# A change to a kernel

A Trainium2 kernel in raw Bass. Each change is traced through the code before it is run; then its result is given, and at the end why.

## The inputs

From the reference program:

~~~python
kernel_name = 'mk_conv_preact_d1_conv_nchw256_61aab5'
_drawn_inputs = setup_inputs
def setup_inputs(seed: int = 0):
    np.random.seed(seed)
    _w = jnp.asarray
    def _rec_inputs():
        import jax
        import jax.numpy as jnp
        _gk = jax.random.key(seed)
        x = -0.0002928 + 1 * jax.random.normal(jax.random.fold_in(_gk, 1), (4, 256, 64, 64), jnp.float32)
        return x
    x = _rec_inputs()
    def _L0_conv_setup():
        import jax, jax.numpy as jnp
        import numpy as np
        B, C, H, W = (4, 256, 64, 64)
        CQ = C // 4
        key = jax.random.key(seed)
        k1, k2, k3, k4, k5 = jax.random.split(key, 5)
        x = jax.random.normal(k1, (B, C, H, W), dtype=jnp.float32)
        Wq = jax.random.normal(k2, (CQ, C), dtype=jnp.float32) * (1.0 / np.sqrt(C))
        Wk = jax.random.normal(k3, (CQ, C), dtype=jnp.float32) * (1.0 / np.sqrt(C))
        Wv = jax.random.normal(k4, (C, C), dtype=jnp.float32) * (1.0 / np.sqrt(C))
        gamma = jax.random.normal(k5, (1,), dtype=jnp.float32)
        return {'x': x, 'Wq': Wq, 'Wk': Wk, 'Wv': Wv, 'gamma': gamma}
    _L0_conv_all = _L0_conv_setup()
    _L0_conv_in = {k: v for k, v in _L0_conv_all.items() if k in ('Wq', 'Wk', 'Wv', 'gamma', )}
    del _L0_conv_all
    return {
        "x": x,
        "L0_conv_Wq": _L0_conv_in["Wq"],
        "L0_conv_Wk": _L0_conv_in["Wk"],
        "L0_conv_Wv": _L0_conv_in["Wv"],
        "L0_conv_gamma": _L0_conv_in["gamma"],
    }
def setup_inputs(seed=0):
    import zlib
    import numpy as np
    out = dict(_drawn_inputs(seed))
    spreads = {}
    factors = {}
    for name, (base, spread) in spreads.items():
        noise = np.random.default_rng([zlib.crc32(name.encode()), seed]).standard_normal(out[name].shape)
        drawn = base * np.exp(spread * noise) if base else spread * noise
        out[name] = jnp.asarray(drawn.astype(out[name].dtype))
    for name, factor in factors.items():
        out[name] = (out[name] * factor).astype(out[name].dtype)
    return out
~~~

## The kernel

This version passes the check below. Parts that the changes do not touch are left out, as marked.

~~~python
import concourse.bass as bass
from concourse import mybir
from contextlib import ExitStack
def groupnorm_attention(nc, x, wqT, wkT, wvT, gamma, out):
    f32, f16, i32 = mybir.dt.float32, mybir.dt.float16, mybir.dt.int32
    ALU, ACT, AX = mybir.AluOpType, mybir.ActivationFunctionType, mybir.AxisListType
    BATCH, C, N = x.shape
    P = 128
    H = C // P
    CQ = wqT.shape[1]
    M = 256
    CPB = N // M
    K = BATCH * CPB
    T = N // P
    GT = 4
    G = T // GT
    GW = GT * M
    MB2 = M // P
    RING = 4
    FGW = 512
    NFG = N // FGW
    NPC = 4
    PC = N // NPC
    VW = 528
    VL0 = 264
    GN = 8
    NG = 32 // GN
    QP = 32
    NQ = P // QP
    NB = M // QP
    CONSTS = 3 + 1 + 2 * NQ - 1
    EPS = 1e-5
    SHIFT = 8.0
    RSQRT_GUESS = 0x5F3759DF
    COEF = 23
    SUB_LEAD = 4
    EXP_LEAD = 3
    FG_FIRST = CPB - 3
    OB = 3
    STAT_FIRST = 1
    COEFS_AT = 5
    NORM_FIRST = 7
    assert 2 * CQ == P and C == H * P and G == NFG == 8 and MB2 == 2 and CPB == 16
    MID, END = 0, 1
    FG_AT = {place: i for i, place in enumerate(
        [(FG_FIRST, g, END) for g in range(7)] + [(FG_FIRST + 1, 0, END)])}
    V_AT = {place: i for i, place in enumerate([(CPB - 1, g, END) for g in range(7)])}
    V_LATE = {place: len(V_AT) + i for i, place in enumerate(
        [(0, 0, END), (0, 1, MID), (0, 1, END), (0, 2, END), (0, 3, MID), (0, 3, END), (0, 4, END),
         (0, 5, MID), (0, 5, END)])}
    NV = 2 * G
    SCORES_AT = {1: 12, 2: 14, 4: 16, 5: 18, 6: 20, 7: 22}
    SCORES_AT.update({n: n + 2 * G for n in range(G, (K - 2) * G, 2)})
    assert len(FG_AT) == NFG and len(V_AT) + len(V_LATE) == NV
    xv = x.rearrange("b (h p) n -> b p h n", p=P)
    ov = out.rearrange("b (h p) n -> b p h n", p=P)
    with ExitStack() as ctx:
        def sb(name, shape, dt):
            return ctx.enter_context(nc.sbuf_tensor(name, shape, dt))
        def sem(name):
            return ctx.enter_context(nc.semaphore(name))
        F1 = sb("F1", [P, N], f16)
        GG = sb("GG", [P, 2, N], f16)
        G1, GL = GG[:, 0, :], GG[:, 1, :]
        V = sb("V", [P, T * VW], f16)
        XH = sb("XH", [P, H, N], f16)
        XL = sb("XL", [P, H, N], f16)
# ... lines 68 to 73 left out
        SC = sb("SC", [P, 2 * T * M], f32)
        x0 = SC[:, T * M:2 * T * M].rearrange("p (h n) -> p h n", h=H)
        wqk = SC[:, 0:H * (P + CQ)].rearrange("p (h q) -> p h q", h=H)
        wv = SC[:, H * (P + CQ):H * (P + CQ + C)].rearrange("p (h v) -> p h v", h=H)
        PH = sb("PH", [P, RING, GW], f16)
        PL = sb("PL", [P, RING, GW], f16)
        OSB = sb("OSB", [P, MB2, C], f32)
        OT = sb("OT", [P, H, MB2, NQ, QP], f32)
        ATT = sb("ATT", [P, H, MB2, NQ, QP], f32)
        RES = sb("RES", [P, 2, H, M], f32)
        xin = sb("xin", [P, H, PC], f32)
        xres = sb("xres", [P, H, M], f32)
        XM = sb("XM", [P, GW], f32)
        MT = sb("MT", [P, GW], f32)
# ... lines 88 to 92 left out
        stats = sb("stats", [P, H, NPC * 2, 6], f32)
# ... lines 94 to 102 left out
        nmean = sb("nmean", [P, 32], f32)
        nrstd = sb("nrstd", [P, 32], f32)
        rscale = sb("rscale", [P, 2, H], f32)
        rbias = sb("rbias", [P, 2, H], f32)
        O = ctx.enter_context(nc.psum_tensor("O", [P, OB, 512], f32))
        S = ctx.enter_context(nc.psum_tensor("S", [P, 2, GW], f32))
        MB = ctx.enter_context(nc.psum_tensor("MB", [P, 512], f32))
# ... lines 110 to 114 left out
        shared0 = MB[:, M + 192:M + 192 + NQ * NB]
        x0n = S[:, 0, :].rearrange("p (i n) -> p i n", i=2)
        x1n = xin[:, 0, :].rearrange("p (i n) -> p i n", i=2)
        w_in = sem("w_in")
        x0_in = [sem(f"x0_in{i}") for i in range(NFG)]
        xin_in = sem("xin_in")
        xres_in = sem("xres_in")
        out_stored = [sem("out_stored0"), sem("out_stored1")]
# ... lines 123 to 129 left out
        coefs_ready = sem("coefs_ready")
        res_coefs = sem("res_coefs")
        x0n_ready = sem("x0n_ready")
        x1n_ready = sem("x1n_ready")
# ... lines 134 to 138 left out
        fg_done = sem("fg_done")
# ... lines 140 to 143 left out
        v_done = sem("v_done")
        s_ready = sem("s_ready")
        s_stored = sem("s_stored")
# ... lines 147 to 151 left out
        mxc_ready = sem("mxc_ready")
        mb_ready = sem("mb_ready")
        sub_ready = sem("sub_ready")
        exp_done = sem("exp_done")
        pl_ready = sem("pl_ready")
        weighed = sem("weighed")
        rden_ready = sem("rden_ready")
        osb_ready = sem("osb_ready")
        ot_ready = sem("ot_ready")
# ... lines 161 to 166 left out
        def sc(s):
            k, g = divmod(s, G)
            first = (k % 2) * T * M + g * GW
            return SC[:, first:first + GW]
        def piece(p):
            return slice(p * PC, (p + 1) * PC)
        def unit(u):
            return slice(u % NFG * FGW, (u % NFG + 1) * FGW)
        def first_bank(i):
            return O[:, i % 5, :] if i % 5 < OB else S[:, 1, (i % 5 - OB) * 512:(i % 5 - OB + 1) * 512]
        def halves(u):
            top, bottom = slice(0, CQ), slice(CQ, P)
            return (bottom, top) if u % 2 else (top, bottom)
        def bank(k, m):
            return O[:, (MB2 * k + m) % OB, :]
        def spare(k):
            return O[:, (MB2 * k + 2) % OB, :]
# ... lines 184 to 190 left out
        def next_fg(k, g, at):
            b, j = divmod(k, CPB)
            if (j, g, at) in FG_AT and b + 1 < BATCH:
                return (b + 1) * NFG + FG_AT[j, g, at]
            return None
        @block.sync
        def _(sp):
            for u in range(NFG):
                sp.dma_start(x0[:, :, unit(u)], xv[0, :, :, unit(u)]).then_inc(x0_in[u], 16)
            sp.dma_start(wqk[:, :, 0:CQ], wqT.rearrange("(h p) q -> p h q", p=P)).then_inc(w_in, 16)
            sp.dma_start(wqk[:, :, CQ:P], wkT.rearrange("(h p) q -> p h q", p=P)).then_inc(w_in, 16)
            sp.dma_start(wqk[:, :, P:P + CQ], wqT.rearrange("(h p) q -> p h q", p=P)).then_inc(w_in, 16)
            sp.dma_start(wv[:, :, :], wvT.rearrange("(h p) v -> p h v", p=P)).then_inc(w_in, 16)
            sp.dma_start(gam[:, :], gamma).then_inc(w_in, 16)
            def residual_input(k):
                b, j = divmod(k, CPB)
                sp.dma_start(xres[:, :, :], xv[b, :, :, j * M:(j + 1) * M]).then_inc(xres_in, 16)
            def store(k):
                b, j = divmod(k, CPB)
                if k == K - 1:
                    sp.wait_ge(last_ready, 1)
                else:
                    sp.wait_ge(out_ready, k + 1)
                sp.dma_start(ov[b, :, :, j * M:(j + 1) * M], RES[:, k % 2, :, :]).then_inc(out_stored[k % 2], 16)
            def regroup(k):
                sp.wait_ge(osb_turned, k + 1)
                if k > 0:
                    sp.wait_ge(out_ready, k)
                for q in range(NQ):
                    for i in range(NQ):
                        sp.dma_start(ATT[q * QP:(q + 1) * QP, :, :, i, :],
                                     OT[i * QP:(i + 1) * QP, :, :, q, :]).then_inc(att_in[q], 16)
            def load(b, p):
                sp.dma_start(xin[:, :, :], xv[b, :, :, piece(p)]).then_inc(xin_in, 16)
            def move_f(u):
                f, g = halves(u)
                sp.wait_ge(fg_done, u + 1)
                sp.dma_start(F1[f, unit(u)], G1[f, unit(u)]).then_inc(f_in[u % NFG], 16)
                sp.dma_start(F1[g, unit(u)], GL[f, unit(u)]).then_inc(f_in[u % NFG], 16)
            def double_g(u):
                f, g = halves(u)
                sp.wait_ge(f_in[u % NFG], 32 * (u // NFG + 1))
                sp.dma_start(GG[f, :, unit(u)], GG[g, :, unit(u)]).then_inc(g_in[u % NFG], 16)
            residual_input(0)
            for u in range(NFG):
# ... lines 236 to 239 left out
            for k in range(K):
                b, j = divmod(k, CPB)
                if k > 0:
                    regroup(k - 1)
                    if j == FG_FIRST + 1 and b + 1 < BATCH:
                        move_f((b + 2) * NFG - 1)
                        double_g((b + 2) * NFG - 1)
                    store(k - 1)
                if k + 1 < K:
                    sp.wait_ge(res_ready, k + 1)
                    residual_input(k + 1)
                if b + 1 < BATCH:
# ... lines 252 to 260 left out
                    if j == STAT_FIRST + NPC - 1:
                        sp.wait_ge(xin_read, (b + 1) * NPC)
                        load(b + 1, 0)
                    elif 0 < p < NPC:
                        sp.wait_ge(xl_ready[1], NFG * (b + 1) + 2 * p)
                        load(b + 1, p)
                    if j == FG_FIRST:
                        for u in range((b + 1) * NFG, (b + 2) * NFG - 1):
                            move_f(u)
                            double_g(u)
            store(K - 1)
            for parity in range(2):
                sp.wait_ge(out_stored[parity], 16 * K // 2)
        @block.gpsimd
        def _(pool):
            pool.memset(V[:, :].rearrange("p (t w) -> p t w", w=VW)[:, :, C:C + 1], 1.0).then_inc(consts, 1)
            pool.memset(ident[:, :], 0.0).then_inc(consts, 1)
            pool.wait_ge(consts, 2)
# ... lines 279 to 281 left out
            for i, shift in enumerate(range(QP - P, P, QP)):
                pool.wait_ge(consts, 4 + i)
                pool.affine_select(out=alike[:, :], in_=alike[:, :], compare_op=ALU.not_equal, fill=1.0,
                                   base=shift, pattern=[[-1, P]], channel_multiplier=1).then_inc(consts, 1)
            pool.wait_ge(w_hi, 1)
            pool.tensor_tensor(wqkl[:, :, :], wqk[:, :, :], wqkh[:, :, :], ALU.subtract).then_inc(w_split, 1)
            pool.tensor_tensor(wvl[:, :, :], wv[:, :, :], wvh[:, :, :], ALU.subtract).then_inc(w_split, 1)
            pool.wait_ge(coefs_ready, 1)
            for u in range(NFG):
                if u >= 2:
                    pool.wait_ge(xl_ready[1], u - 1)
                pool.tensor_scalar(x1n[:, u % 2, :], x0[:, 1, unit(u)], nmean[:, 1:2], nrstd[:, 1:2],
                                   ALU.subtract, ALU.mult).then_inc(x1n_ready, 1)
                pool.wait_ge(x1n_ready, u + 1)
                pool.wait_ge(xh_ready, H * u + 2)
                pool.tensor_tensor(XL[:, 1, unit(u)], x1n[:, u % 2, :], XH[:, 1, unit(u)],
                                   ALU.subtract).then_inc(xl_ready[1], 1)
            def low_weights(s):
                pool.wait_ge(exp_done, s + 1)
                pool.tensor_tensor(PL[:, s % RING, :], sc(s), PH[:, s % RING, :], ALU.subtract).then_inc(pl_ready, 1)
            def residual(k):
# ... lines 303 to 318 left out
            def low_input(b, p):
                for h in range(H):
                    pool.wait_ge(xh_ready, H * NFG + H * (NPC * (b - 1) + p) + h + 1)
                    pool.tensor_tensor(XL[:, h, piece(p)], xin[:, h, :], XH[:, h, piece(p)],
                                       ALU.subtract).then_inc(xl_ready[h], 2)
            for s in range(EXP_LEAD):
                low_weights(s)
            for n in range(K * G):
                k, g = divmod(n, G)
# ... lines 328 to 337 left out
        def _(pe):
            mm = nc.tensor.matmul
            def project_fg(u, o):
                b, i = divmod(u, NFG)
                w = slice(i % 2 * CQ, i % 2 * CQ + P)
                if b == 0:
                    pe.wait_ge(xh_ready, H * i + 2)
                else:
                    for h in range(H):
                        pe.wait_ge(xl_ready[h], b * NFG + i + 1)
                for h in range(H):
                    mm(o, wqkh[:, h, w], XH[:, h, unit(i)], start=h == 0, stop=False)
                    mm(o, wqkl[:, h, w], XH[:, h, unit(i)], start=False, stop=False)
                for h in range(H):
                    if b == 0:
                        pe.wait_ge(xl_ready[h], i + 1)
                    m = mm(o, wqkh[:, h, w], XL[:, h, unit(i)], start=False, stop=h == H - 1)
                m.then_inc(fg_ready, 1)
            def project_v(u, bank):
                for i in range(2):
                    t = u % NV * 2 + i
                    o = bank[:, i * C:(i + 1) * C]
                    for h in range(H):
                        xh, xl = XH[:, h, t * P:(t + 1) * P], XL[:, h, t * P:(t + 1) * P]
                        mm(o, xh, wvh[:, h, :], start=h == 0, stop=False)
                        mm(o, xh, wvl[:, h, :], start=False, stop=False)
                        m = mm(o, xl, wvh[:, h, :], start=False, stop=h == H - 1)
                m.then_inc(v_ready, 1)
            def scores(q):
                k, g = divmod(q, G)
                cols = slice((k % CPB) * M, (k % CPB + 1) * M)
                def rows(a, i):
                    t = (g + a) * GT + i
                    return slice(t * P, (t + 1) * P)
                def to(a, i):
                    return S[:, a, i * M:(i + 1) * M]
                for a in range(2):
                    if q > 0:
                        pe.wait_ge(s_maxed, q)
                        pe.wait_ge(s_stored, q - 1 + a)
                    for i in (0, 2):
                        mm(to(a, i), F1[:, rows(a, i)], G1[:, cols], start=True, stop=False)
                for i in (0, 2, 1, 3):
                    for a, half in enumerate((slice(0, CQ), slice(CQ, P))):
                        mm(to(a, i), F1[half, rows(a, i)], GL[half, cols], start=i % 2 == 1, stop=i % 2 == 0)
                for a in range(2):
                    for i in (1, 3):
                        m = mm(to(a, i), F1[:, rows(a, i)], G1[:, cols], start=False, stop=True)
                    m.then_inc(s_ready, 1)
            def weigh(n, m):
                k, g = divmod(n, G)
                o = bank(k, m)
                for i in range(GT):
                    t = g * GT + i
                    vh = V[:, t * VW:t * VW + C + 1]
                    vl = V[:, t * VW + VL0:t * VW + VL0 + C]
                    cols = slice(i * M + m * P, i * M + (m + 1) * P)
                    mm(o[:, 0:C + 1], PH[:, n % RING, cols], vh, start=t == 0, stop=False)
                    mm(o[:, 0:C], PH[:, n % RING, cols], vl, start=False, stop=False)
                    w = mm(o[:, 0:C + 1], PL[:, n % RING, cols], vh, start=False, stop=t == T - 1)
                if m == MB2 - 1:
                    w.then_inc(weighed, 1)
            def share_maxima(c, o):
                pe.wait_ge(mxs_ready, c + 1)
                mm(o[:, 0:NQ * NB], alike[:, :], mxs[:, :, :].rearrange("p i j -> p (i j)"),
                   start=True, stop=True).then_inc(mx_shared, 1)
            def turn_output(k):
                pe.wait_ge(osb_ready, MB2 * (k + 1))
                for h in range(H):
                    for m in range(MB2):
                        r = nc.tensor.transpose(spare(k)[:, h * M + m * P:h * M + (m + 1) * P],
                                                OSB[:, m, h * P:(h + 1) * P], ident[:, :])
                r.then_inc(ot_ready, 1)
            pe.wait_ge(consts, CONSTS)
            pe.wait_ge(w_split, 2)
            for u in range(NFG):
                if u >= 3:
                    pe.wait_ge(v_done, u - 2)
                project_fg(u, first_bank(2 * u))
                if u >= 2:
                    pe.wait_ge(fg_done, u - 1)
                project_v(u, first_bank(2 * u + 1))
            def later_v(u):
                if u == NFG:
                    pe.wait_ge(fg_done, NFG - 1)
                else:
                    pe.wait_ge(v_done, max(u - 2, NFG))
                project_v(u, O[:, u % OB, :])
            later_v(NFG)
            pe.wait_ge(xl_ready[0], NFG)
            pe.wait_ge(fg_done, NFG)
            pe.wait_ge(v_done, NFG - 1)
            for i in range(G // 2):
                pe.wait_ge(f_in[2 * i], 32)
                pe.wait_ge(f_in[2 * i + 1], 32)
                if i == 0:
                    pe.wait_ge(g_in[0], 16)
                scores(2 * i)
                later_v(NFG + 1 + i)
            later_v(NFG + 5)
            scores(G)
            later_v(NFG + 6)
            share_maxima(0, shared0)
            later_v(NFG + 7)
            scores(G + 2)
            def extra(k, g, at):
                u = next_fg(k, g, at)
                if u is not None:
                    pe.wait_ge(osb_ready, MB2 * k)
                    pe.wait_ge(fg_done, u)
                    project_fg(u, spare(k))
                u = next_v(k, g, at)
                if u is not None:
                    pe.wait_ge(osb_ready, MB2 * k)
                    pe.wait_ge(v_done, u)
                    project_v(u, spare(k))
            for n in range(K * G):
                k, g = divmod(n, G)
                b, j = divmod(k, CPB)
                q = SCORES_AT.get(n)
                if g == 4 and k + 1 < K:
                    pe.wait_ge(mxc_ready, k + 2)
                if q is not None:
                    nb, i = divmod(q // G, CPB)
# ... lines 462 to 464 left out
                    if q % G == 0 and i % 2 == 0:
                        pe.wait_ge(g_in[i // 2], 16 * (nb + 1))
                    scores(q)
                pe.wait_ge(pl_ready, n + 1)
                if g == 0:
                    if j == FG_FIRST + 1 and b + 1 < BATCH:
                        pe.wait_ge(fg_done, (b + 1) * NFG + 7)
                    if j == FG_FIRST + 2 and b + 1 < BATCH:
                        pe.wait_ge(fg_done, (b + 2) * NFG)
                if j == 0:
                    pe.wait_ge(v_done, b * NV + max(2 * g + 2, len(V_AT)) if b else NV)
                if g == 0 and j == 1:
                    pe.wait_ge(v_done, (b + 1) * NV)
                weigh(n, 0)
                extra(k, g, MID)
                if g == 3 and k + 1 < K:
                    read = min(n + 2 * G + 1, K * G) if k > 0 else 2 * G
                    pe.wait_ge(s_stored, read)
                    pe.wait_ge(s_maxed, read)
                    share_maxima(k + 1, S[:, 0, :])
                if g == 0 and k > 0:
                    pe.wait_ge(osb_ready, MB2 * (k - 1) + 1)
                weigh(n, 1)
                extra(k, g, END)
            turn_output(K - 1)
        @block.scalar
        def _(act):
            def store(q):
                act.wait_ge(s_ready, q + 1)
                if q % 2 == 1:
                    act.wait_ge(s_maxed, q)
                if q >= 2 * G:
                    act.wait_ge(pl_ready, q - 2 * G + 1)
                nc.scalar.activation(sc(q), S[:, q % 2, :], ACT.Copy).then_inc(s_stored, 1)
            def exps(s):
                act.wait_ge(sub_ready, s + 1)
                if s >= RING:
                    act.wait_ge(weighed, s - RING + 1)
                nc.scalar.activation(PH[:, s % RING, :], sc(s), ACT.Exp, bias=SHIFT)
                nc.scalar.activation(sc(s), sc(s), ACT.Exp, bias=SHIFT).then_inc(exp_done, 1)
            def round_fg(u, o):
                act.wait_ge(fg_ready, u + 1)
                nc.scalar.copy(G1[:, unit(u)], o).then_inc(fg_hi, 1)
            def round_v(u, o):
                first = u % NV * 2 * VW
                vh = V[:, first:first + 2 * VW].rearrange("p (t w) -> p t w", w=VW)[:, :, 0:C]
                act.wait_ge(v_ready, u + 1)
                nc.scalar.copy(vh, o.rearrange("p (t c) -> p t c", c=C)).then_inc(v_hi, 1)
            def extra(k, g, at):
                u = next_fg(k, g, at)
                if u is not None:
                    round_fg(u, spare(k))
                u = next_v(k, g, at)
                if u is not None:
                    round_v(u, spare(k))
# ... lines 520 to 523 left out
            for u in range(NFG + 2):
                if u < NFG:
                    for h in range(H):
                        nc.scalar.activation(XH[:, h, unit(u)], x0[:, h, unit(u)], ACT.Identity,
                                             bias=rbias[:, 0, h:h + 1], scale=nrstd[:, h:h + 1]).then_inc(xh_ready, 1)
                if u >= 2:
                    round_fg(u - 2, first_bank(2 * (u - 2)))
                    round_v(u - 2, first_bank(2 * (u - 2) + 1))
            def later_v(u):
                round_v(u, O[:, u % OB, :])
            later_v(NFG)
            act.wait_ge(w_split, 2)
            for i in range(G // 2):
                store(2 * i)
                store(2 * i + 1)
                later_v(NFG + 1 + i)
            later_v(NFG + 5)
            for h in range(H):
                act.wait_ge(xl_ready[h], NFG)
            store(G)
            store(G + 1)
            later_v(NFG + 6)
            later_v(NFG + 7)
            exps(0)
            store(G + 2)
            store(G + 3)
            for s in range(1, EXP_LEAD):
                exps(s)
            for n in range(K * G):
                k, g = divmod(n, G)
                b, j = divmod(k, CPB)
                if n + EXP_LEAD < K * G:
                    exps(n + EXP_LEAD)
                q = SCORES_AT.get(n)
                if q is not None:
                    store(q)
                    store(q + 1)
                extra(k, g, MID)
                extra(k, g, END)
                if g in (4, 6) and b + 1 < BATCH and NORM_FIRST <= j < NORM_FIRST + NPC:
                    p, h = j - NORM_FIRST, g // 2 - 2
                    act.wait_ge(xn_ready, H * (b * NPC + p) + h + 1)
                    nc.scalar.copy(XH[:, h, piece(p)], xin[:, h, :]).then_inc(xh_ready, 1)
        @block.vector
        def _(dve):
# ... lines 569 to 571 left out
                def step(ins):
                    done[0] += 1
                    ins.then_inc(coef_step, 1)
                    dve.wait_ge(coef_step, done[0])
                return step
            def group_means(n):
                step = stepper(n, 0)
                for h in range(H):
                    last = ve.bn_aggr(mv[:, h, :], stats[:, h, :, :].rearrange("p a b -> p (a b)"))
                step(last)
                ve.tensor_copy(cm[:, 0:H], mv[:, :, 0])
                step(ve.tensor_copy(cv[:, 0:H], mv[:, :, 1]))
                flat = "p a b -> p (a b)"
                ve.transpose(tm[:, :, :].rearrange(flat), cm[:, :])
                step(ve.transpose(tv[:, :, :].rearrange(flat), cv[:, :]))
                step(ve.tensor_reduce(gmean, tm[:, :, :], axis=AX.X, op=ALU.add))
                step(ve.tensor_scalar(gmean, gmean, 1.0 / GN, None, ALU.mult))
# ... lines 589 to 598 left out
            def newton(step):
                step(ve.tensor_tensor(gt[:, :], gvar[:, :], gr, ALU.mult))
                step(ve.scalar_tensor_tensor(gt[:, :], gt[:, :], -0.5, gr, ALU.mult, ALU.mult))
                step(ve.scalar_tensor_tensor(gr, gt[:, :], 1.5, gr, ALU.add, ALU.mult))
# ... lines 603 to 609 left out
            def finish_roots(n):
                step = stepper(n, 16)
                newton(step)
                newton(step)
# ... lines 614 to 623 left out
            def normalise(buf, h):
                return ve.tensor_scalar(buf, buf, nmean[:, h:h + 1], nrstd[:, h:h + 1], ALU.subtract, ALU.mult)
            def maximum(q):
                c, g = divmod(q, G)
                scores = S[:, q % 2, :]
                dve.wait_ge(s_ready, q + 1)
                if g == 0:
                    return
                if g == 1:
                    dve.wait_ge(s_stored, q)
                    if c > 0:
                        dve.wait_ge(mx_turned, c)
                    ve.tensor_tensor(XM[:, :], scores, sc(q - 1), ALU.max).then_inc(s_maxed, 2)
                    return
                if q % 2 == 0:
                    dve.wait_ge(s_stored, q + 1)
                dve.wait_ge(s_maxed, q + 1 if q % 2 == 0 else q - 1)
                ve.tensor_tensor(XM[:, :], scores, XM[:, :], ALU.max).then_inc(s_maxed, 1)
            def turn_maxima(c):
                dve.wait_ge(s_maxed, G * (c + 1))
                if c > 0:
                    dve.wait_ge(mxq_ready, c)
                ve.transpose(MT[:, :], XM[:, :]).then_inc(mx_turned, 1)
            def quadrant_maxima(c):
                dve.wait_ge(mx_turned, c + 1)
                ve.tensor_reduce(mxq, MT[:, :].rearrange("p (i j n) -> p j i n", i=GT, j=NB), axis=AX.XY,
                                 op=ALU.max).then_inc(mxq_ready, 1)
                dve.wait_ge(mxq_ready, c + 1)
                if c == 0:
                    dve.wait_ge(places, 2)
                else:
                    dve.wait_ge(mx_shared, c)
                ve.tensor_tensor(mxs[:, :, :], place[:, :, :], mxq.unsqueeze(1).to_broadcast([P, NQ, NB]),
                                 ALU.mult).then_inc(mxs_ready, 1)
            def column_maxima(c, o):
                dve.wait_ge(mx_shared, c + 1)
                if c > 0:
                    dve.wait_ge(mb_ready, c)
                ve.tensor_reduce(mxc[:, :], o[:, 0:NQ * NB].rearrange("p (i j) -> p j i", i=NQ), axis=AX.X,
                                 op=ALU.max).then_inc(mxc_ready, 1)
            def spread_maxima(c):
                dve.wait_ge(mxc_ready, c + 1)
                if c > 0:
                    dve.wait_ge(sub_ready, c * G)
                ve.transpose(MB[:, 0:M], mxc[:, :].unsqueeze(2).to_broadcast([P, NB, QP])).then_inc(mb_ready, 1)
            def subtract(s):
                k = s // G
                dve.wait_ge(mb_ready, k + 1)
                dve.wait_ge(s_stored, s + 1)
                tile = sc(s).rearrange("p (i m) -> p i m", i=GT)
                ve.tensor_tensor(tile, tile, MB[:, 0:M].unsqueeze(1).to_broadcast([P, GT, M]),
                                 ALU.subtract).then_inc(sub_ready, 1)
            def low_fg(u, o):
                dve.wait_ge(fg_hi, u + 1)
                ve.tensor_tensor(GL[:, unit(u)], o, G1[:, unit(u)], ALU.subtract).then_inc(fg_done, 1)
            def low_v(u, o):
                first = u % NV * 2 * VW
                group = V[:, first:first + 2 * VW].rearrange("p (t w) -> p t w", w=VW)
                dve.wait_ge(v_hi, u + 1)
                ve.tensor_tensor(group[:, :, VL0:VL0 + C], o.rearrange("p (t c) -> p t c", c=C),
                                 group[:, :, 0:C], ALU.subtract).then_inc(v_done, 1)
            def extra(k, g, at):
                u = next_fg(k, g, at)
                if u is not None:
                    low_fg(u, spare(k))
                u = next_v(k, g, at)
                if u is not None:
                    low_v(u, spare(k))
            def divide(k):
                dve.wait_ge(weighed, (k + 1) * G)
                for m in range(MB2):
                    r = ve.reciprocal(rden[:, m:m + 1], bank(k, m)[:, C:C + 1])
                r.then_inc(rden_ready, 1)
# ... lines 697 to 703 left out
            def turn_blocks(k):
                dve.wait_ge(osb_ready, MB2 * (k + 1))
                if k > 0:
                    for q in range(NQ):
                        dve.wait_ge(att_in[q], 16 * NQ * k)
                ve.transpose(OT[:, :, :, :, :].rearrange("p h m q n -> p h m (q n)"),
                             OSB[:, :, :].rearrange("p m (h c) -> p h m c", h=H)).then_inc(osb_turned, 1)
            def add_residual(k):
                dve.wait_ge(res_ready, k + 1)
                dve.wait_ge(ot_ready, 1)
                ve.tensor_tensor(RES[:, k % 2, :, :], spare(k).rearrange("p (h m) -> p h m", h=H),
                                 RES[:, k % 2, :, :], ALU.add).then_inc(last_ready, 1)
            ve.memset(place[:, :, :], 0.0).then_inc(places, 1)
            dve.wait_ge(places, 1)
            for i in range(NQ):
                last = ve.memset(place[i * QP:(i + 1) * QP, i, :], 1.0)
            last.then_inc(places, 1)
            ve.memset(cm[:, :], 0.0)
            ve.memset(cv[:, :], 1.0)
            for u in range(NFG):
                dve.wait_ge(x0_in[u], 16)
                for h in range(H):
                    last = ve.bn_stats(stats[:, h, u, :], x0[:, h, unit(u)])
            last.then_inc(x0_measured, 1)
            dve.wait_ge(x0_measured, 1)
            group_means(0)
# ... lines 730 to 739 left out
            for u in range(NFG + 2):
                if u < NFG:
# ... lines 742 to 745 left out
                    ve.tensor_tensor(XL[:, 0, unit(u)], x0n[:, u % 2, :], XH[:, 0, unit(u)],
                                     ALU.subtract).then_inc(xl_ready[0], 1)
                if u >= 2:
                    low_fg(u - 2, first_bank(2 * (u - 2)))
                    low_v(u - 2, first_bank(2 * (u - 2) + 1))
            def later_v(u):
                low_v(u, O[:, u % OB, :])
            later_v(NFG)
            for i in range(G // 2):
                maximum(2 * i + 1)
                maximum(2 * i)
                if i < G // 2 - 1:
                    later_v(NFG + 1 + i)
            turn_maxima(0)
            quadrant_maxima(0)
            later_v(NFG + 4)
            later_v(NFG + 5)
            column_maxima(0, shared0)
            spread_maxima(0)
            subtract(0)
            maximum(G + 1)
            maximum(G)
            later_v(NFG + 6)
            subtract(1)
            later_v(NFG + 7)
            maximum(G + 3)
            maximum(G + 2)
            for s in range(2, SUB_LEAD):
                subtract(s)
            for n in range(K * G):
                k, g = divmod(n, G)
                b, j = divmod(k, CPB)
# ... lines 778 to 780 left out
                q = SCORES_AT.get(n)
                if q is not None:
                    maximum(q + 1)
                if n + SUB_LEAD < K * G:
                    subtract(n + SUB_LEAD)
                if q is not None:
                    maximum(q)
                if n == 2:
                    turn_maxima(1)
                    quadrant_maxima(1)
                if g == 7 and k + 2 < K:
                    turn_maxima(k + 2)
                if g == 1 and k > 0:
                    turn_blocks(k - 1)
                if g == 1 and 0 < k < K - 1:
                    quadrant_maxima(k + 1)
                if g == 3 and k + 1 < K:
                    column_maxima(k + 1, S[:, 0, :])
                    spread_maxima(k + 1)
                extra(k, g, MID)
# ... lines 801 to 829 left out
def kernel(**inputs):
# ... lines 831 to 844 left out
    args = [nc.dram_tensor(n, a.shape, f32, kind="ExternalInput").ap() for n, a in arrays.items()]
    out = nc.dram_tensor("out", (b, c, hh * ww), f32, kind="ExternalOutput").ap()
# ... lines 847 to 850 left out
~~~

## The check

Each version is built for the chip and then run in the instruction-level simulator with its race detector on. The run must end, and the outputs must be finite and agree with the reference within bounds. A version can fail by a data race, a semaphore race, a deadlock, NaN or inf, wrong values, a read of memory that it has not written, or a refusal by the build. The simulator fills memory that was never written with NaN and refuses most reads of bytes that still belong to an earlier tile. The race detector takes semaphore waits and drains, with what follows from them, as order. Queue order serves between TensorE's matmuls and transposes, except in the row-tile case below; on another engine it does not order a compute instruction's write after an earlier compute instruction's read, whatever the distance. It also counts as data races, when nothing orders them, two engines on one PSUM bank and 32-partition quadrant, reads included; two matmuls from different row tiles of one tiling mode into one bank and quadrant; and two Pool instructions in which different Q7 cores both read or both write the same 16 partitions, the cores being counted from each operand's start partition. A wait on an engine's compute instruction covers its earlier compute instructions. Most reads of SBUF or PSUM bytes last written under another tensor's name are refused, padding included.

## Change 1, to the kernel above

~~~diff
--- before.py
+++ after.py
@@ -35,7 +35,7 @@
     COEF = 23
     SUB_LEAD = 4
     EXP_LEAD = 3
-    FG_FIRST = CPB - 3
+    FG_FIRST = CPB - 4
     OB = 3
     STAT_FIRST = 1
     COEFS_AT = 5
@@ -43,7 +43,7 @@
     assert 2 * CQ == P and C == H * P and G == NFG == 8 and MB2 == 2 and CPB == 16
     MID, END = 0, 1
     FG_AT = {place: i for i, place in enumerate(
-        [(FG_FIRST, g, END) for g in range(7)] + [(FG_FIRST + 1, 0, END)])}
+        [(FG_FIRST, g, END) for g in range(7)] + [(FG_FIRST + 1, 7, END)])}
     V_AT = {place: i for i, place in enumerate([(CPB - 1, g, END) for g in range(7)])}
     V_LATE = {place: len(V_AT) + i for i, place in enumerate(
         [(0, 0, END), (0, 1, MID), (0, 1, END), (0, 2, END), (0, 3, MID), (0, 3, END), (0, 4, END),
@@ -51,6 +51,10 @@
     NV = 2 * G
     SCORES_AT = {1: 12, 2: 14, 4: 16, 5: 18, 6: 20, 7: 22}
     SCORES_AT.update({n: n + 2 * G for n in range(G, (K - 2) * G, 2)})
+    FIRST_SUB = [(3,), (4, 5), (), (), (8,), (9,), (10,), (11,)]
+    FIRST_EXP = [(), (3,), (4,), (5,), (6,), (7,), (8,), (9, 10)]
+    X0_PIECES = [slice(0, 1024), slice(1024, 2048), slice(2048, 3072), slice(3072, 3584), slice(3584, 4096)]
+    VU = NFG - 1
     assert len(FG_AT) == NFG and len(V_AT) + len(V_LATE) == NV
     xv = x.rearrange("b (h p) n -> b p h n", p=P)
     ov = out.rearrange("b (h p) n -> b p h n", p=P)
@@ -116,7 +120,7 @@
         x0n = S[:, 0, :].rearrange("p (i n) -> p i n", i=2)
         x1n = xin[:, 0, :].rearrange("p (i n) -> p i n", i=2)
         w_in = sem("w_in")
-        x0_in = [sem(f"x0_in{i}") for i in range(NFG)]
+        x0_in = [sem(f"x0_in{i}") for i in range(len(X0_PIECES))]
         xin_in = sem("xin_in")
         xres_in = sem("xres_in")
         out_stored = [sem("out_stored0"), sem("out_stored1")]
@@ -154,6 +158,9 @@
         sub_ready = sem("sub_ready")
         exp_done = sem("exp_done")
         pl_ready = sem("pl_ready")
+        sub_first = sem("sub_first")
+        exp_first = sem("exp_first")
+        pl_first = sem("pl_first")
         weighed = sem("weighed")
         rden_ready = sem("rden_ready")
         osb_ready = sem("osb_ready")
@@ -173,7 +180,13 @@
         def unit(u):
             return slice(u % NFG * FGW, (u % NFG + 1) * FGW)
         def first_bank(i):
-            return O[:, i % 5, :] if i % 5 < OB else S[:, 1, (i % 5 - OB) * 512:(i % 5 - OB + 1) * 512]
+            return O[:, i % 5 - 2, :] if i % 5 >= 2 else S[:, 1, i % 5 * 512:(i % 5 + 1) * 512]
+        def first_fg(u):
+            return first_bank(max(2 * u - 1, 0))
+        def first_v(u):
+            return first_bank(2 * u + 2) if u < VU else O[:, (u + 2) % OB, :]
+        FIRST = slice(0, GW // 2)
+        REST = slice(GW // 2, GW)
         def halves(u):
             top, bottom = slice(0, CQ), slice(CQ, P)
             return (bottom, top) if u % 2 else (top, bottom)
@@ -195,8 +208,8 @@
             return None
         @block.sync
         def _(sp):
-            for u in range(NFG):
-                sp.dma_start(x0[:, :, unit(u)], xv[0, :, :, unit(u)]).then_inc(x0_in[u], 16)
+            for i, cols in enumerate(X0_PIECES):
+                sp.dma_start(x0[:, :, cols], xv[0, :, :, cols]).then_inc(x0_in[i], 16)
             sp.dma_start(wqk[:, :, 0:CQ], wqT.rearrange("(h p) q -> p h q", p=P)).then_inc(w_in, 16)
             sp.dma_start(wqk[:, :, CQ:P], wkT.rearrange("(h p) q -> p h q", p=P)).then_inc(w_in, 16)
             sp.dma_start(wqk[:, :, P:P + CQ], wqT.rearrange("(h p) q -> p h q", p=P)).then_inc(w_in, 16)
@@ -223,8 +236,11 @@
             def load(b, p):
                 sp.dma_start(xin[:, :, :], xv[b, :, :, piece(p)]).then_inc(xin_in, 16)
             def move_f(u):
+                b, i = divmod(u, NFG)
                 f, g = halves(u)
                 sp.wait_ge(fg_done, u + 1)
+                if b > 0:
+                    sp.wait_ge(s_ready, (b * CPB - 1) * G + i // 2 * 2 + 2)
                 sp.dma_start(F1[f, unit(u)], G1[f, unit(u)]).then_inc(f_in[u % NFG], 16)
                 sp.dma_start(F1[g, unit(u)], GL[f, unit(u)]).then_inc(f_in[u % NFG], 16)
             def double_g(u):
@@ -242,8 +258,14 @@
                 if k > 0:
                     regroup(k - 1)
                     if j == FG_FIRST + 1 and b + 1 < BATCH:
-                        move_f((b + 2) * NFG - 1)
-                        double_g((b + 2) * NFG - 1)
+                        for u in range(0, 6, 2):
+                            move_f((b + 1) * NFG + u)
+                            move_f((b + 1) * NFG + u + 1)
+                            if u > 0:
+                                double_g((b + 1) * NFG + u - 2)
+                                double_g((b + 1) * NFG + u - 1)
+                    if j == FG_FIRST + 2 and b + 1 < BATCH:
+                        move_f((b + 1) * NFG + 7)
                     store(k - 1)
                 if k + 1 < K:
                     sp.wait_ge(res_ready, k + 1)
@@ -264,10 +286,12 @@
                     elif 0 < p < NPC:
                         sp.wait_ge(xl_ready[1], NFG * (b + 1) + 2 * p)
                         load(b + 1, p)
-                    if j == FG_FIRST:
-                        for u in range((b + 1) * NFG, (b + 2) * NFG - 1):
-                            move_f(u)
-                            double_g(u)
+                    if j == FG_FIRST + 1:
+                        move_f((b + 1) * NFG + 6)
+                        for u in range(4, 7):
+                            double_g((b + 1) * NFG + u)
+                    if j == FG_FIRST + 2:
+                        double_g((b + 1) * NFG + 7)
             store(K - 1)
             for parity in range(2):
                 sp.wait_ge(out_stored[parity], 16 * K // 2)
@@ -286,12 +310,12 @@
             pool.wait_ge(w_hi, 1)
             pool.tensor_tensor(wqkl[:, :, :], wqk[:, :, :], wqkh[:, :, :], ALU.subtract).then_inc(w_split, 1)
             pool.tensor_tensor(wvl[:, :, :], wv[:, :, :], wvh[:, :, :], ALU.subtract).then_inc(w_split, 1)
-            pool.wait_ge(coefs_ready, 1)
+            pool.wait_ge(res_coefs, 1)
             for u in range(NFG):
                 if u >= 2:
                     pool.wait_ge(xl_ready[1], u - 1)
-                pool.tensor_scalar(x1n[:, u % 2, :], x0[:, 1, unit(u)], nmean[:, 1:2], nrstd[:, 1:2],
-                                   ALU.subtract, ALU.mult).then_inc(x1n_ready, 1)
+                pool.tensor_scalar(x1n[:, u % 2, :], x0[:, 1, unit(u)], nrstd[:, 1:2], rbias[:, 0, 1:2],
+                                   ALU.mult, ALU.add).then_inc(x1n_ready, 1)
                 pool.wait_ge(x1n_ready, u + 1)
                 pool.wait_ge(xh_ready, H * u + 2)
                 pool.tensor_tensor(XL[:, 1, unit(u)], x1n[:, u % 2, :], XH[:, 1, unit(u)],
@@ -321,7 +345,11 @@
                     pool.wait_ge(xh_ready, H * NFG + H * (NPC * (b - 1) + p) + h + 1)
                     pool.tensor_tensor(XL[:, h, piece(p)], xin[:, h, :], XH[:, h, piece(p)],
                                        ALU.subtract).then_inc(xl_ready[h], 2)
-            for s in range(EXP_LEAD):
+            pool.wait_ge(exp_first, 1)
+            pool.tensor_tensor(PL[:, 0, FIRST], sc(0)[:, FIRST], PH[:, 0, FIRST], ALU.subtract).then_inc(pl_first, 1)
+            pool.wait_ge(exp_done, 1)
+            pool.tensor_tensor(PL[:, 0, REST], sc(0)[:, REST], PH[:, 0, REST], ALU.subtract).then_inc(pl_ready, 1)
+            for s in range(1, EXP_LEAD):
                 low_weights(s)
             for n in range(K * G):
                 k, g = divmod(n, G)
@@ -384,10 +412,10 @@
                     for i in (1, 3):
                         m = mm(to(a, i), F1[:, rows(a, i)], G1[:, cols], start=False, stop=True)
                     m.then_inc(s_ready, 1)
-            def weigh(n, m):
+            def weigh(n, m, tiles=range(GT)):
                 k, g = divmod(n, G)
                 o = bank(k, m)
-                for i in range(GT):
+                for i in tiles:
                     t = g * GT + i
                     vh = V[:, t * VW:t * VW + C + 1]
                     vl = V[:, t * VW + VL0:t * VW + VL0 + C]
@@ -395,7 +423,7 @@
                     mm(o[:, 0:C + 1], PH[:, n % RING, cols], vh, start=t == 0, stop=False)
                     mm(o[:, 0:C], PH[:, n % RING, cols], vl, start=False, stop=False)
                     w = mm(o[:, 0:C + 1], PL[:, n % RING, cols], vh, start=False, stop=t == T - 1)
-                if m == MB2 - 1:
+                if m == MB2 - 1 and GT - 1 in tiles:
                     w.then_inc(weighed, 1)
             def share_maxima(c, o):
                 pe.wait_ge(mxs_ready, c + 1)
@@ -411,34 +439,34 @@
             pe.wait_ge(consts, CONSTS)
             pe.wait_ge(w_split, 2)
             for u in range(NFG):
-                if u >= 3:
-                    pe.wait_ge(v_done, u - 2)
-                project_fg(u, first_bank(2 * u))
-                if u >= 2:
-                    pe.wait_ge(fg_done, u - 1)
-                project_v(u, first_bank(2 * u + 1))
+                if u == 3:
+                    pe.wait_ge(fg_done, 1)
+                if u > 3:
+                    pe.wait_ge(v_done, u - 3)
+                project_fg(u, first_fg(u))
+                if u > 0:
+                    if u > 2:
+                        pe.wait_ge(fg_done, u - 1)
+                    project_v(u - 1, first_v(u - 1))
             def later_v(u):
-                if u == NFG:
-                    pe.wait_ge(fg_done, NFG - 1)
-                else:
-                    pe.wait_ge(v_done, max(u - 2, NFG))
-                project_v(u, O[:, u % OB, :])
-            later_v(NFG)
+                pe.wait_ge(v_done, max(u - 2, VU - 1))
+                if u == VU + 1:
+                    pe.wait_ge(fg_done, NFG)
+                project_v(u, first_v(u))
             pe.wait_ge(xl_ready[0], NFG)
-            pe.wait_ge(fg_done, NFG)
-            pe.wait_ge(v_done, NFG - 1)
+            pe.wait_ge(fg_done, NFG - 1)
+            pe.wait_ge(v_done, NFG - 3)
             for i in range(G // 2):
                 pe.wait_ge(f_in[2 * i], 32)
                 pe.wait_ge(f_in[2 * i + 1], 32)
                 if i == 0:
                     pe.wait_ge(g_in[0], 16)
                 scores(2 * i)
-                later_v(NFG + 1 + i)
-            later_v(NFG + 5)
+                later_v(VU + 2 * i)
+                later_v(VU + 2 * i + 1)
             scores(G)
-            later_v(NFG + 6)
+            later_v(NV - 1)
             share_maxima(0, shared0)
-            later_v(NFG + 7)
             scores(G + 2)
             def extra(k, g, at):
                 u = next_fg(k, g, at)
@@ -455,7 +483,7 @@
                 k, g = divmod(n, G)
                 b, j = divmod(k, CPB)
                 q = SCORES_AT.get(n)
-                if g == 4 and k + 1 < K:
+                if g == 4 and 0 < k < K - 1:
                     pe.wait_ge(mxc_ready, k + 2)
                 if q is not None:
                     nb, i = divmod(q // G, CPB)
@@ -465,6 +493,11 @@
                     if q % G == 0 and i % 2 == 0:
                         pe.wait_ge(g_in[i // 2], 16 * (nb + 1))
                     scores(q)
+                if n == 0:
+                    pe.wait_ge(pl_first, 1)
+                    for m in range(MB2):
+                        pe.wait_ge(v_done, NV - 2 + m)
+                        weigh(0, m, range(GT // 2))
                 pe.wait_ge(pl_ready, n + 1)
                 if g == 0:
                     if j == FG_FIRST + 1 and b + 1 < BATCH:
@@ -472,19 +505,22 @@
                     if j == FG_FIRST + 2 and b + 1 < BATCH:
                         pe.wait_ge(fg_done, (b + 2) * NFG)
                 if j == 0:
-                    pe.wait_ge(v_done, b * NV + max(2 * g + 2, len(V_AT)) if b else NV)
+                    pe.wait_ge(v_done, b * NV + max(2 * g + 2, len(V_AT)) if b else NV - 1 if n == 0 else NV)
                 if g == 0 and j == 1:
                     pe.wait_ge(v_done, (b + 1) * NV)
-                weigh(n, 0)
+                tiles = range(GT) if n > 0 else range(GT // 2, GT)
+                weigh(n, 0, tiles)
                 extra(k, g, MID)
-                if g == 3 and k + 1 < K:
-                    read = min(n + 2 * G + 1, K * G) if k > 0 else 2 * G
+                if n == 4:
+                    share_maxima(1, shared0)
+                if g == 3 and 0 < k < K - 1:
+                    read = min(n + 2 * G + 1, K * G)
                     pe.wait_ge(s_stored, read)
                     pe.wait_ge(s_maxed, read)
                     share_maxima(k + 1, S[:, 0, :])
                 if g == 0 and k > 0:
                     pe.wait_ge(osb_ready, MB2 * (k - 1) + 1)
-                weigh(n, 1)
+                weigh(n, 1, tiles)
                 extra(k, g, END)
             turn_output(K - 1)
         @block.scalar
@@ -527,37 +563,42 @@
                         nc.scalar.activation(XH[:, h, unit(u)], x0[:, h, unit(u)], ACT.Identity,
                                              bias=rbias[:, 0, h:h + 1], scale=nrstd[:, h:h + 1]).then_inc(xh_ready, 1)
                 if u >= 2:
-                    round_fg(u - 2, first_bank(2 * (u - 2)))
-                    round_v(u - 2, first_bank(2 * (u - 2) + 1))
-            def later_v(u):
-                round_v(u, O[:, u % OB, :])
-            later_v(NFG)
+                    round_fg(u - 2, first_fg(u - 2))
+                if u >= 3:
+                    round_v(u - 3, first_v(u - 3))
             act.wait_ge(w_split, 2)
             for i in range(G // 2):
                 store(2 * i)
                 store(2 * i + 1)
-                later_v(NFG + 1 + i)
-            later_v(NFG + 5)
+                round_v(VU + 2 * i, first_v(VU + 2 * i))
+                round_v(VU + 2 * i + 1, first_v(VU + 2 * i + 1))
             for h in range(H):
                 act.wait_ge(xl_ready[h], NFG)
             store(G)
+            round_v(NV - 1, first_v(NV - 1))
             store(G + 1)
-            later_v(NFG + 6)
-            later_v(NFG + 7)
-            exps(0)
+            act.wait_ge(sub_first, 1)
+            nc.scalar.activation(PH[:, 0, FIRST], sc(0)[:, FIRST], ACT.Exp, bias=SHIFT)
+            nc.scalar.activation(sc(0)[:, FIRST], sc(0)[:, FIRST], ACT.Exp, bias=SHIFT).then_inc(exp_first, 1)
+            act.wait_ge(sub_ready, 1)
+            nc.scalar.activation(PH[:, 0, REST], sc(0)[:, REST], ACT.Exp, bias=SHIFT)
+            nc.scalar.activation(sc(0)[:, REST], sc(0)[:, REST], ACT.Exp, bias=SHIFT).then_inc(exp_done, 1)
+            exps(1)
             store(G + 2)
             store(G + 3)
-            for s in range(1, EXP_LEAD):
-                exps(s)
+            exps(2)
             for n in range(K * G):
                 k, g = divmod(n, G)
                 b, j = divmod(k, CPB)
-                if n + EXP_LEAD < K * G:
+                if k > 0 and n + EXP_LEAD < K * G:
                     exps(n + EXP_LEAD)
                 q = SCORES_AT.get(n)
                 if q is not None:
                     store(q)
                     store(q + 1)
+                if k == 0:
+                    for s in FIRST_EXP[g]:
+                        exps(s)
                 extra(k, g, MID)
                 extra(k, g, END)
                 if g in (4, 6) and b + 1 < BATCH and NORM_FIRST <= j < NORM_FIRST + NPC:
@@ -720,10 +761,11 @@
             last.then_inc(places, 1)
             ve.memset(cm[:, :], 0.0)
             ve.memset(cv[:, :], 1.0)
-            for u in range(NFG):
-                dve.wait_ge(x0_in[u], 16)
-                for h in range(H):
-                    last = ve.bn_stats(stats[:, h, u, :], x0[:, h, unit(u)])
+            for i, cols in enumerate(X0_PIECES):
+                dve.wait_ge(x0_in[i], 16)
+                for u in range(cols.start // FGW, cols.stop // FGW):
+                    for h in range(H):
+                        last = ve.bn_stats(stats[:, h, u, :], x0[:, h, unit(u)])
             last.then_inc(x0_measured, 1)
             dve.wait_ge(x0_measured, 1)
             group_means(0)
@@ -746,32 +788,31 @@
                     ve.tensor_tensor(XL[:, 0, unit(u)], x0n[:, u % 2, :], XH[:, 0, unit(u)],
                                      ALU.subtract).then_inc(xl_ready[0], 1)
                 if u >= 2:
-                    low_fg(u - 2, first_bank(2 * (u - 2)))
-                    low_v(u - 2, first_bank(2 * (u - 2) + 1))
-            def later_v(u):
-                low_v(u, O[:, u % OB, :])
-            later_v(NFG)
+                    low_fg(u - 2, first_fg(u - 2))
+                if u >= 3:
+                    low_v(u - 3, first_v(u - 3))
             for i in range(G // 2):
                 maximum(2 * i + 1)
                 maximum(2 * i)
                 if i < G // 2 - 1:
-                    later_v(NFG + 1 + i)
+                    low_v(VU + 2 * i, first_v(VU + 2 * i))
+                    low_v(VU + 2 * i + 1, first_v(VU + 2 * i + 1))
             turn_maxima(0)
             quadrant_maxima(0)
-            later_v(NFG + 4)
-            later_v(NFG + 5)
+            maximum(G + 1)
             column_maxima(0, shared0)
             spread_maxima(0)
-            subtract(0)
-            maximum(G + 1)
-            maximum(G)
-            later_v(NFG + 6)
+            for part, done in ((FIRST, sub_first), (REST, sub_ready)):
+                half = sc(0)[:, part].rearrange("p (i m) -> p i m", i=GT // 2)
+                ve.tensor_tensor(half, half, MB[:, 0:M].unsqueeze(1).to_broadcast([P, GT // 2, M]),
+                                 ALU.subtract).then_inc(done, 1)
             subtract(1)
-            later_v(NFG + 7)
+            low_v(NV - 3, first_v(NV - 3))
+            low_v(NV - 2, first_v(NV - 2))
             maximum(G + 3)
+            subtract(2)
             maximum(G + 2)
-            for s in range(2, SUB_LEAD):
-                subtract(s)
+            low_v(NV - 1, first_v(NV - 1))
             for n in range(K * G):
                 k, g = divmod(n, G)
                 b, j = divmod(k, CPB)
@@ -781,20 +822,28 @@
                 q = SCORES_AT.get(n)
                 if q is not None:
                     maximum(q + 1)
-                if n + SUB_LEAD < K * G:
+                if k > 0 and n + SUB_LEAD < K * G:
                     subtract(n + SUB_LEAD)
                 if q is not None:
                     maximum(q)
                 if n == 2:
                     turn_maxima(1)
+                    subtract(6)
+                    subtract(7)
                     quadrant_maxima(1)
+                if n == 4:
+                    column_maxima(1, shared0)
+                    spread_maxima(1)
+                if k == 0:
+                    for s in FIRST_SUB[g]:
+                        subtract(s)
                 if g == 7 and k + 2 < K:
                     turn_maxima(k + 2)
                 if g == 1 and k > 0:
                     turn_blocks(k - 1)
                 if g == 1 and 0 < k < K - 1:
                     quadrant_maxima(k + 1)
-                if g == 3 and k + 1 < K:
+                if g == 3 and 0 < k < K - 1:
                     column_maxima(k + 1, S[:, 0, :])
                     spread_maxima(k + 1)
                 extra(k, g, MID)
~~~

### Trace

1. Hunks in order.
   - `FG_FIRST` goes 13 to 12, and the last `FG_AT` place becomes (13, 7, END).
   - New tables `FIRST_SUB`, `FIRST_EXP`, `X0_PIECES`, `VU`=7.
   - `x0_in` has 5 semaphores. New semaphores: `sub_first`, `exp_first`, `pl_first`.
   - `first_bank` is remapped: 0,1 to S[:,1], and 2,3,4 to O. `first_fg`, `first_v`, `FIRST` and `REST` are new.
   - Sync: five x0 loads; `move_f` waits `s_ready`; moves and doublings spread over j=13 and 14.
   - Pool: `res_coefs`, an x*nrstd+rbias form, and a split first low-weight step.
   - PE: partial `weigh`, reordered prologue, `share_maxima(1, shared0)` at n=4.
   - ACT and DVE: matching prologues, chunk 0 tables, `column_maxima(1, shared0)` at n=4.

2. x0 pieces. Units per piece are 0-1, 2-3, 4-5, 6, 7, so all 8 `stats` slots are written. Each semaphore gets one 16 and is waited at 16. The last `bn_stats` still carries `x0_measured`.

3. Pool's operands. Does `rbias[:, 0, 1:2]` exist when Pool reads it? `pool.wait_ge(res_coefs, 1)` replaces `coefs_ready`. The lines incrementing either are left out (`spread_coefficients`). ACT forms XH with the same bias and scale, so XL = (x*nrstd+rbias) - XH is the right small remainder. Both scalars are f32 [P,1] in SBUF and legal on Pool. Nothing printed contradicts the wait.

4. Prologue bank reuse. The issue order is fg0(0), fg1(1), v0(2), fg2(3), v1(4), fg3(5), v2(6), fg4(7), v3(8), fg5(9), v4(10), fg6(11), v5(12), fg7(13), v6(14), so index i reuses the bank of i-5.
   - fg3 needs fg0: `fg_done` 1. v2 needs fg1: `fg_done` 2.
   - fg4 needs v0: `v_done` 1. v3 needs fg2: `fg_done` 3. Middle: fg6 needs v2: `v_done` 3.
   - Last: fg7 needs v3: `v_done` 4; v6 needs fg5: `fg_done` 6. All match.

   On ACT and DVE the order fg(u-2), v(u-3) ends at u=9 with fg7, v6. v0 precedes fg2 on PE, and no evacuation is asked for before its projection can issue.

5. Entry to scores. S[:,1] last held v4 (10) and fg6 (11); `fg_done` 7 and `v_done` 5 cover them. S[:,0] held `x0n`; `xl_ready[0]` 8 covers it.
   - later_v(7) uses O[0] (v5): `v_done` 6. later_v(8) uses O[1] (fg7): `fg_done` 8. later_v(9) uses O[2] (v6): `v_done` 7.
   - Afterwards u waits for u-3 through `v_done` u-2; u=15 waits for 13, v12 in O[2]. No bank is rewritten early.

6. Could the later prologue deadlock? DVE's loop gives `s_maxed` 8 and `v_done` 13. scores(8) needs 8, later_v(15) needs 13. ACT does store(8), round_v(15), then store(9), which waits `s_maxed` 9. `maximum(9)` needs `s_ready` 10, `s_stored` 9 and `mx_turned` 1, all earlier, and raises `s_maxed` to 10. scores(10) can then run once store(9) makes `s_stored` 10. The dropped `maximum(G)` was only a wait, since g==0 returns.
   DVE then subtracts both halves, subtract(1), low_v(13), low_v(14), maximum(11), subtract(2), maximum(10), low_v(15). `maximum(10)` waits `s_stored` 11, from store(10), which ACT reaches after exps(1); exps(1) needs only `sub_ready` 2. No cycle.

7. Split step 0. `FIRST` is columns 0:512, tiles i=0,1 of 256 each. ACT works on `FIRST` after `sub_first` while DVE writes `REST`: disjoint bytes. Pool reads after `exp_first`, PE after `pl_first`. PE fills O[0] after `v_done` 14 (v13) and O[1] after 15 (v14). The second halves follow `pl_ready` 1. `start` is true only at t=0, nothing else enters those banks between, and `weighed` fires only with tile 3 of m=1. From n=1, `v_done` 16 is required.

8. Chunk 0 tables. Subtracts: 0,1,2 | 3 | 4,5 | 6,7 at n=2 | 8, 9, 10, 11 at n=4..7, then subtract(12) at n=8. Exps: 0,1,2 | 3..8 at n=1..6 | 9,10 at n=7 | 11 at n=8. Each step appears once, in order.
   - exps(4) at n=2: `sub_ready` 5, `weighed` 1. exps(8) at n=6: `sub_ready` 9, `weighed` 5. exps(10) at n=7: `weighed` 7.
   - PE at n needs `pl_ready` n+1: n=3 needs exps(3), issued at ACT n=1; n=7 needs exps(7), issued at n=5.
   - store(23) at n=7 waits `pl_ready` 8, from exps(7).

   These advance.

9. MB at n=4. Does PE's `share_maxima(1, shared0)` write the MB bank while DVE reads MB in `subtract`? It waits `mxs_ready` 2, from `quadrant_maxima(1)` at n=2, traced after subtract(6) and subtract(7). All eight chunk 0 subtracts precede it on DVE, and a wait covers earlier instructions. Next comes `column_maxima(1)`, waiting `mx_shared` 2; FIRST_SUB[2] and [3] are empty. `spread_maxima(1)` waits `sub_ready` 8, already reached. subtract(8) follows with `mb_ready` 2. No collision.
   The dropped k=0 wait on `mxc_ready` protected S[:,0], which share 1 no longer uses.

10. GG overwritten early? At k=12 scores take chunk 14, at k=13 chunk 15, both in G unit 7. Units 0..6 serve chunks up to 13, last scored at k=11. ACT writes unit u after `fg_ready`, which follows those scores on PE. Unit 7 is projected at (13, 7, END), after the chunk 15 scores issued at g=6.

11. F1 overwritten early? Chunk 15 at k=13 still reads every F1 unit. `sp.wait_ge(s_ready, (b * CPB - 1) * G + i // 2 * 2 + 2)` uses the new batch: for b=1, i=0 it is 122, covering scores 120 and 121; i=5 gives 126; i=7 gives 128. Score g reads F1 unit g, so the read is finished.

12. Spare banks. spare(12) is bank(13,0), guarded by `fg_done` (b+1)*8+7 at (13,0). spare(13) is bank(14,0), guarded by `fg_done` (b+2)*8 at (14,0). DVE's low_fg for unit 7 sits at (13,7), before it needs anything from n=14.

13. Sync stalls. At k=13 sync does regroup(12), moves 0..5 (blocked to n=13.4), doubles 0..3, store(12), then the residual load, move 6 (13.6) and doubles 4..6. Scores at 13.4 and 13.6 need no later sync work: regroup(12) comes first, and the chunk 13 residual was loaded in iteration 12. At n=14.0 PE needs `g_in[0]` and the F units, already sent. F unit 7 is needed at 14.6; sync sends it after regroup(13), which needs DVE's turn at (14,1). That turn depends only on units 0 and 1. Part of `residual` and the PE lines before `scores(q)` are left out, but the printed order has no cycle.

14. XH and XL for the next batch. Normalising runs j=7..10 and projection starts at j=12, behind `xl_ready`. Pool's call sites are left out; the wait protects the data.

15. Forecast: the riskiest new access is the F1 rewrite at k=13, closed by the `s_ready` wait in `move_f`; next is the MB write at n=4, closed by `mxs_ready` 2. No fault was found, so a pass is expected, with the remaining doubt in unseen lines.

Verdict before the run: it passes the check (chance of passing: 86 in 100).

### Result

The version failed with a data race.

~~~text
RaceCondition: Single-core race (core 0)
READ(MB) without proper synchronization with prior op WRITE(MB) which is DVE instruction #104, but this READ is only synchronized with DVE instructions through #103.
Prior Instruction I-27440 : DVE StreamTranspose wait:S[mxc_ready]>=1 out=[dt.float32@MB_set:[[512, 128], [1, 256]]] in=[dt.float32@mxc_set:[[8, 128], [1, 8], [0, 32]]]  update:S[mb_ready]++1
Current Instruction I-27441 : DVE TensorTensor out=[dt.float32@SC_set:[[16384, 128], [1, 512]]] in=[dt.float32@SC_set:[[16384, 128], [1, 512]], dt.float32@MB_set:[[512, 128], [0, 2], [1, 256]]] op=AluOpType.subtract  update:S[sub_first]++1
~~~

## Trying a fix

The message says that the first half-width subtract, which updates `sub_first`, reads MB with DVE ordered only through #103, while the MB write is DVE #104, the transpose in `spread_maxima(0)` that raises `mb_ready`. The old `subtract(0)` began with `dve.wait_ge(mb_ready, k + 1)` and a wait on `s_stored`. The change replaced that call by the loop over `FIRST` and `REST` and kept neither wait. The `s_stored` one is still met: `maximum(G + 1)` waits for 9. Nothing replaces the other, and queue order on DVE does not make the write visible to the read. The repair must supply `mb_ready` 1 before both halves; one wait ahead of the loop covers both. `subtract(1)` and later steps still wait inside `subtract`, so no other printed subtract has the slip.

~~~diff
--- before.py
+++ after.py
@@ -803,4 +803,5 @@
             column_maxima(0, shared0)
             spread_maxima(0)
+            dve.wait_ge(mb_ready, 1)
             for part, done in ((FIRST, sub_first), (REST, sub_ready)):
                 half = sc(0)[:, part].rearrange("p (i m) -> p i m", i=GT // 2)
~~~

The wait holds both halves until the transpose has completed, and that transpose stands just before it on the same engine, so no cycle can arise and no count changes. The scores in sc(0) are already ordered by the `s_stored` wait for 9. The remaining risk is a second fault hidden behind the first: the F1 moves at j=13, the MB sharing at n=4, or a left-out line. The printed counts for these agree, so a pass is likely. Chance of passing: 83 in 100.

The patched version passed the check.

The run confirms that `mb_ready` 1 was the missing order and that no other fault in the change trips the check; the patched version was not run on a chip. The patch cures the race with the wait that `subtract(0)` held. The `FIRST`/`REST` split and the rest of the change stay. No other place needs mending.

## Why change 1 failed

The deciding rule is the check's: a DVE read after a DVE write of the same bytes needs a semaphore wait or an explicit drain between them; by the Trainium skill's Vector engine page, the pipeline flush after each DVE op is no substitute. Before the change, the `mb_ready` wait in `subtract(0)` gave that order. A chip run of this version was not made. The page's stale cases are a [P,1] scalar and the tail of a tile just written. This read takes all 256 columns just written, starting at column 0, which is neither of those cases exactly. The rule is broken, but whether these bytes come back stale is unsettled.

The trace in hindsight. Step 7 went wrong. It checked the split through `sub_first`, `exp_first` and `pl_first`, starting at ACT, and never set the new DVE loop beside its neighbour `spread_maxima(0)`. Step 6 passed the same place with "DVE then subtracts both halves", asking only about deadlock.

Following DVE from `.then_inc(mb_ready, 1)` to the next read of `MB[:, 0:M]` would have shown that no wait stands between them.

Step 9 is sound for chunk 1, where `subtract(8)` still goes through `subtract` and waits for `mb_ready` 2. That check of the MB bank was not repeated for chunk 0. Step 15 therefore closed with "No fault was found" while naming the `F1` rewrite and the write at n=4 as the risks; neither stopped the patched version. The bank indices and semaphore counts of steps 4, 5 and 6 hold on recount.

To carry over. When a helper call is replaced by inline code, list the waits in the helper's body and find each one again before the new instructions. A DVE read of bytes that an earlier DVE instruction wrote needs a semaphore wait that covers the write, or a drain instruction, between the two; one wait may serve several reads.
